# A change to a kernel

A Trainium2 kernel in raw Bass. Each change is traced through the code before it is run; then its result is given, and at the end why.

## The inputs

From the reference program:

~~~python
kernel_name = 'mk_adaln_d2_jaxref_r8_6ab921'
~~~

The reference program's inputs, by name, type and shape:

~~~text
L0_attn_x: float32 [8, 512, 128]
L0_attn_Wp: float32 [128, 32]
L0_attn_bp: float32 [32]
L0_attn_Wo: float32 [32, 128]
L0_attn_bo: float32 [128]
L0_attn_log_neg_lambdas: float32 [2, 16]
L0_attn_B_param: float32 [2, 16]
L0_attn_C_param: float32 [2, 16, 16]
L0_attn_ln_gamma: float32 [128]
L0_attn_ln_beta: float32 [128]
L0_ffn_w1_w: float32 [512, 128]
L0_ffn_w1_s: float32 [512]
L0_ffn_w2_w: float32 [512, 128]
L0_ffn_w2_s: float32 [512]
L0_ffn_h1_w: float32 [512, 512]
L0_ffn_h1_s: float32 [512]
L0_ffn_h2_w: float32 [512, 512]
L0_ffn_h2_s: float32 [512]
L0_ffn_w3_w: float32 [128, 512]
L0_ffn_w3_s: float32 [128]
L0_c: float32 [8, 128]
L0_wmod: float32 [128, 768]
L1_attn_Wq: float32 [128, 1024]
L1_attn_Wk: float32 [128, 1024]
L1_attn_Wv: float32 [128, 256]
L1_attn_Wo: float32 [256, 128]
L1_attn_Wg: float32 [128, 8]
L1_attn_bg: float32 [8]
L1_attn_Wog: float32 [128, 256]
L1_ffn_W1: float32 [128, 512]
L1_ffn_b1: float32 [512]
L1_ffn_A1: float32 [3, 128, 8]
L1_ffn_B1: float32 [3, 8, 512]
L1_ffn_R1: float32 [128, 3]
L1_ffn_W2: float32 [512, 128]
L1_ffn_b2: float32 [128]
L1_ffn_A2: float32 [3, 512, 8]
L1_ffn_B2: float32 [3, 8, 128]
L1_ffn_R2: float32 [512, 3]
L1_c: float32 [8, 128]
L1_wmod: float32 [128, 768]
~~~

## The kernel

This version passes the check below. Parts that the changes do not touch are left out, as marked.

~~~python
from contextlib import ExitStack
import concourse.bass as bass
from concourse import mybir
F32 = mybir.dt.float32
F32R = mybir.dt.float32r
I32 = mybir.dt.int32
I16 = mybir.dt.int16
ACT = mybir.ActivationFunctionType
ALU = mybir.AluOpType
AX_X = mybir.AxisListType.X
P = 128
B = 8
S = 512
T = S // P
D = 128
SD = 32
NH = 8
DV = 32
HV = NH * DV
# ... lines 20 to 23 left out
ER = E * R
AR = ER + E
DK = 128
C = P // 2
NC = S // C
Q = S // 2
LN_EPS = 1e-5
GATE_NORM = 16.0
GLO = 32
W1, W2, H1, H2, W3 = 0, 512, 1024, 3072, 5120
WCOLS = 5632
VO, F1 = 0, 512
VCOLS = 1024
C_IDENT = 0
C_WP = C_IDENT + P
C_SCALE = C_WP + SD
C_GAMMA = C_SCALE + 4 * KH
C_BETA, C_W3S, C_BO, COLS = C_GAMMA + 1, C_GAMMA + 2, C_GAMMA + 3, C_GAMMA + 4
R_B, R_BP, R_LAM, R_C = 0, 1, 2, 3
R_WO = R_C + 2 * SD
ROWS = R_WO + D
L_WO = 0
L_AR1 = L_WO + 2 * D
L_WAR2 = L_AR1 + AR
L_BG = L_WAR2 + KH * (D + AR)
L1COLS = L_BG + 1
SA, CA, GA, SB, CB, GB = range(6)
def build(nc, d, out):
    with ExitStack() as ctx:
# ... lines 53 to 60 stand in the diff
        r["neg_half"] = sb("neg_half", [P, T])
        r["mod"] = sb("mod", [P, 2, 4, B])
        r["gain_ffn0"] = sb("gain_ffn0", [P, B])
        r["l1"] = sb("l1", [P, L1COLS])
        r["wo"] = r["l1"][:, L_WO:L_WO + 2 * D].rearrange("p (q n) -> p q n", q=2)
        r["ar1"] = r["l1"][:, L_AR1:L_AR1 + AR]
        r["war2"] = r["l1"][:, L_WAR2:L_BG].rearrange("p (k n) -> p k n", k=KH)
        r["gate_bias"] = sb("gate_bias", [P, 1])
        r["wg"] = sb("wg", [P, GLO])
        r["cut"], r["start"] = [sb(f"cut{n}", [P, P]) for n in range(2)], sb("start", [P, P])
        r["ahead"], r["cut_saved"] = ctx.enter_context(nc.semaphore("ahead")), ctx.enter_context(nc.semaphore("first_cut_saved"))
        r["ones"] = sb("ones", [P, P])
        with ExitStack() as layer0:
            def sb0(name, shape):
                return layer0.enter_context(nc.sbuf_tensor(name, shape, F32))
            r["gain_attn0"], r["bias_attn0"] = sb0("gain_attn0", [P, B, D]), sb0("bias_attn0", [P, B, D])
            r["ssm_u"] = sb0("ssm_u", [2 * SD, S])
            for name, shape in (("out", [P, T, D]), ("hT", [P, S]), ("state", [P, S]), ("zn", [P, T, D])):
                r[f"ssm_{name}"] = [sb0(f"ssm_{name}{s}", shape) for s in range(2)]
        r["v_hi"] = sb("v_hi", [P, VCOLS], F32R)
        r["v_lo"] = sb("v_lo", [P, VCOLS], F32R)
        r["m_hi"] = sb("m_hi", [P, NH, P], F32R)
        r["m_lo"] = sb("m_lo", [P, NH, P], F32R)
        r["b1s"] = sb("b1s", [3 * GLO, HID], F32R)
        r["b2s"] = sb("b2s", [3 * GLO, D], F32R)
        r["gain_attn1"] = sb("gain_attn1", [P, B, D])
        r["gain_ffn1"] = sb("gain_ffn1", [P, B, D])
        r["h_split"] = [[sb(f"h_{q}{s}", [P, S], F32R) for q in ("hi", "lo")] for s in range(2)]
        r["h_full"] = [sb(f"h_full{s}", [P, S]) for s in range(2)]
        r["norm_out"] = [sb(f"norm_out{s}", [P, S]) for s in range(2)]
        psum = [ctx.enter_context(nc.psum_tensor(f"bank{n}", [P, S], F32)) for n in range(8)]
        with ExitStack() as block0:
            def sb0(name, shape, dt=F32):
                return block0.enter_context(nc.sbuf_tensor(name, shape, dt))
# ... lines 95 to 118 left out
def over(ap, axis, shape):
    return ap.unsqueeze(axis).broadcast_to(shape)
# ... lines 121 to 130 left out
def steps(eng, first, step):
    first()
# ... lines 133 to 141 left out
def norm_buffers(sb, sem, tag, slots):
# ... lines 143 to 149 left out
    } for s in range(slots)]
def norm_moments(dve, r, n, i, tile):
    for t in range(T):
        ins = dve.bn_stats(n["stats"][:, t, :], tile(t))
    ins.then_inc(n["stats_ready"], 1)
    wait_apart(dve, r, n["stats_ready"], i + 1)
    for t in range(T):
        ins = dve.bn_aggr(n["mv"][:, t, :], n["stats"][:, t, :])
    ins.then_inc(n["moments_ready"], 1)
def norm_rstd(pool, r, n, i):
    wait_apart(pool, r, n["moments_ready"], i + 1)
    pool.tensor_scalar(n["var"][:, :], n["mv"][:, :, 1], LN_EPS, None, ALU.add).then_inc(n["var_ready"], 1)
    pool.wait_ge(n["var_ready"], i + 1)
    pool.tensor_tensor(n["rstd"][:, :], n["var"][:, :], r["neg_half"][:, :], ALU.pow).then_inc(n["rstd_ready"], 1)
def norm_apply(dve, n, i, tile):
    dve.wait_ge(n["rstd_ready"], i + 1)
    for t in range(T):
        ins = dve.tensor_scalar(n["out"][:, t, :], tile(t), n["mv"][:, t, 0:1], n["rstd"][:, t:t + 1], ALU.subtract, ALU.mult)
    ins.then_inc(n["ready"], 1)
def flip(pe, bank, src, r):
    for t in range(T):
        ins = pe.transpose(bank[:, t * P:(t + 1) * P], src(t), r["ident"][:, :])
    return ins
def modulate(act, r, dst, bank, layer, kind, b):
# ... lines 174 to 181 stand in the diff
    return mm
def value_mm(pe, ps, r, h, k):
    for t in (2 * k, 2 * k + 1):
        c = slice(t * P, (t + 1) * P)
        o = (t % 2) * HV
        mm = split_mm(pe, ps[:, o:o + HV], [x[:, c] for x in h], (r["v_hi"][:, VO:VO + HV], r["v_lo"][:, VO:VO + HV]), True, True)
    return mm
def cut_gates(act, r, cut, ps):
    ps, bias = by_chunk(ps[:, 0:P]), r["gate_bias"][:, 0:1]
# ... lines 191 to 198 stand in the diff
    CUTS = (0, 1024, 1792, 2560, 3328, 4096, 4864, WCOLS)
    PIECES = len(CUTS) - 1
    PARTS = (0, 1024, 3328, 4864, WCOLS)
    PART = (0, 1, 1, 1, 2, 2, 3)
    SUMS = len(PARTS) - 1
    STRIPS = 2 * SD
    SPREAD = ("gain_attn0", "bias_attn0", "gain_attn1", "gain_ffn1")
    SPREADS = [(0, 0), (1, 0), (0, 1), (1, 1), (2, 0), (2, 1), (3, 0), (3, 1)]
    SOON = [(0, SA), (0, CA), (0, GA)]
    LATER = [(0, SB), (0, CB), (1, SA), (1, CA), (1, SB), (1, CB), (1, GA), (1, GB), (0, GB)]
    TILES = [(s, 0, m) for s in range(SLOTS) for m in range(KH)] + [(s, k, m) for k in (1, 2) for s in range(SLOTS) for m in range(KH)]
    N = len(TILES)
    N0 = SLOTS * KH
    with ExitStack() as ctx:
        def sb(name, shape, dt=F32):
            return ctx.enter_context(nc.sbuf_tensor(name, shape, dt))
        def within(stack):
            return lambda name, shape, dt=F32: stack.enter_context(nc.sbuf_tensor(name, shape, dt))
        sem = ctx.enter_context(Signals(nc))
        slots = range(SLOTS)
        def pair(name, shape, dt=F32, alloc=sb):
            return [alloc(f"{name}{s}", shape, dt) for s in slots]
        gate_mag, gate_sgn, gate_col = sb("gate_mag", [P, 4 * B]), sb("gate_sgn", [P, 4 * B]), sb("gate_col", [P, 4 * B])
# ... lines 222 to 224 left out
        rows = sb("rows", [STRIPS, ROWS])
# ... lines 226 to 235 left out
        ffn_out = [r["h_full"][s][:, :].rearrange("p (t n) -> p t n", t=T) for s in slots]
        hf = pair("ffn_h", [P, S])
        h, gate = r["h_split"], r["norm_out"]
        full = [sb(f"ffn_full{m}", [P, S]) for m in range(4)]
# ... lines 240 to 242 left out
        hid0 = [[sb(f"ffn_g0_{q}{s}", [P, KH, S], F32R) for q in ("hi", "lo")] for s in slots]
        with ExitStack() as early:
            cT, scT, wmod = within(early)("cT", [P, 2, B]), within(early)("scT", [P, 2, B]), within(early)("wmod", [P, 2, 6, D])
        hid1 = [[sb(f"ffn_g1_{q}{s}", [P, KH, S], F32R) for q in ("hi", "lo")] for s in slots]
        hid = [[hid0[s], hid1[s]] for s in slots]
# ... lines 248 to 252 left out
        m_raw = v_raw[:, 0:NH * P]
        b12 = sb("b12", [3 * GLO, HID + D + 1])
        stage = sb("stage", [P, (NH + 2) * P])
# ... lines 256 to 353 left out
        def piece(k):
            return slice(CUTS[k], CUTS[k + 1])
# ... lines 356 to 359 left out
        with nc.Block() as block:
            @block.sync
            def _(sp):
                def load_x(p):
                    src = d["x"][2 * p:2 * p + 2].rearrange("b (t p) n -> p b t n", p=P)
                    sp.dma_start(r["x"][:, 2 * p:2 * p + 2, :, :], src).then_inc(loaded_x[1 + p], 16)
                def load_w(k):
                    at = slice(PARTS[k], PARTS[k + 1])
                    sp.dma_start(w_raw[:, at], d["w_all"][:, at]).then_inc(loaded_w[k], 16)
                sp.dma_start(rows[:, :], d["rows"]).then_inc(loaded_rows, 16)
                sp.dma_start(cT[:, :, :], d["cT"]).then_inc(loaded_cond, 16)
                sp.dma_start(wmod[:, 0, 0:3, :], d["wmod"][:, 0, 0:3, :]).then_inc(loaded_soon, 16)
                sp.dma_start(r["cols"][:, :], d["cols"]).then_inc(loaded_cols, 16)
# ... lines 373 to 376 left out
                sp.dma_start(wmod[:, 0, 3:6, :], d["wmod"][:, 0, 3:6, :]).then_inc(loaded_later, 16)
                sp.dma_start(wmod[:, 1, :, :], d["wmod"][:, 1, :, :]).then_inc(loaded_later, 16)
                load_x(2)
                load_x(3)
                sp.dma_start(r["wg"][:, :], d["wg"]).then_inc(loaded_keep, 16)
                sp.dma_start(r["l1"][:, :], d["l1"]).then_inc(loaded_keep, 16)
                sp.wait_ge(updated, B)
                sp.dma_start(wqT[:, :, :], d["WqT"]).then_inc(loaded_qk, 16)
                sp.dma_start(wkT[:, :, :], d["WkT"]).then_inc(loaded_qk, 16)
                sp.dma_start(v_raw[:, :], d["v_all"]).then_inc(loaded_l1, 16)
                sp.dma_start(b12[:, :], d["B12"]).then_inc(loaded_l1, 16)
                sp.wait_ge(cut_ready, 1)
                save_cut(sp, r, 0, r["cut_saved"])
            @block.vector
            def _(dve):
# ... lines 392 to 416 left out
                def apply(n, b, dst):
                    dve.wait_ge(n["rstd_ready"], b + 1)
                    for t in range(T):
                        ins = dve.tensor_scalar(dst[:, t, :], x_of(b)[:, t, :], n["mv"][:, b, t, 0:1], n["rstd"][:, b, t:t + 1], ALU.subtract, ALU.mult)
# ... lines 421 to 425 left out
                def modulations(k0, k1, ps):
                    src = ps[:, 0:(k1 - k0) * B].rearrange("p (k b) -> p k b", b=B)
                    dst = r["mod"][:, :, :, :].rearrange("p l k b -> p (l k) b")
                    for one in range(2):
                        dve.tensor_scalar(dst[:, k0 + one:k1:2, :], src[:, one:k1 - k0:2, :], float(one), None, ALU.add).then_inc(mod_ready, 1)
                def gates(k0, k1, ps, at):
                    g = ps[:, at * B:(at + k1 - k0) * B]
                    here = slice(k0 * B, k1 * B)
# ... lines 434 to 451 left out
                def scan(p):
# ... lines 453 to 455 left out
                    dve.tensor_tensor_scan(state[p % 2][0:STRIPS, :], lam_col[:, 0:1].broadcast_to([STRIPS, S]), u[:, :], 0.0, ALU.mult, ALU.add).then_inc(scanned, 1)
# ... lines 457 to 468 left out
                def update(b):
                    z = zn[b % 2]
                    dve.wait_ge(znormed, b - 1)
                    dve.tensor_tensor(z[:, :, :], z[:, :, :], over(r["gain_attn0"][:, b, :], 1, [P, T, D]), ALU.mult).then_inc(gained, 1)
# ... lines 473 to 501 left out
                def prepare():
                    for b in slots:
# ... lines 504 to 514 left out
                    dve.tensor_tensor(b_gap[:, :], rows[:, R_BP:R_BP + 1], bank("gap", 0)[0:STRIPS, 0:1], ALU.subtract).then_inc(gap_ready, 1)
                    dve.wait_ge(gap_ready, 1)
                    dve.tensor_tensor(b_bias[:, :], b_gap[:, :], rows[:, R_B:R_B + 1], ALU.mult).then_inc(bias_ready, 1)
                    dve.wait_ge(cleared, 3)
                    for s in slots:
                        at = slice(s * SD, (s + 1) * SD)
# ... lines 521 to 559 left out
                for i in range(PAIRS):
                    e = 2 * i + 2
                    layer0(i)
                    for j in range(N0, N):
# ... lines 564 to 577 left out
                        if i == 3:
# ... lines 579 to 587 left out
                            if j == 16:
                                lo = slice(2 * GLO, 3 * GLO)
# ... lines 590 to 595 left out
            def _(pool):
# ... lines 597 to 603 left out
                def add_bias(b):
# ... lines 605 to 609 left out
                    pool.tensor_tensor(x_of(b), x_of(b), over(r["bias_attn0"][:, b, :], 1, [P, T, D]), ALU.add).then_inc(biased, 1)
                pool.memset(r["neg_half"][:, :], -0.5).then_inc(r["set_up"], 1)
                pool.memset(r["ones"][:, :], 1.0).then_inc(ones_set, 1)
                for s in slots:
# ... lines 614 to 616 left out
                for b in slots:
# ... lines 618 to 642 left out
                for b in slots:
                    rescale_shift(n_att, b)
                for b in slots:
                    pool.wait_ge(att_h_ready, b + 1)
                    pool.tensor_tensor(h[b][1][:, :], r["h_full"][b][:, :], h[b][0][:, :].bitcast(F32), ALU.subtract).then_inc(att_h_low, 1)
                for tile in (*r["cut"], r["start"]):
                    pool.memset(tile[:, :], 0.0).then_inc(blank, 1)
            @block.scalar
            def _(act):
# ... lines 652 to 676 left out
                def bring_u(p):
# ... lines 678 to 680 left out
                    act.activation(u[:, :], bank("u", p)[0:STRIPS, :], ACT.Identity, scale=rows[:, R_B:R_B + 1], bias=b_bias[:, 0:1]).then_inc(u_ready, 1)
                def spread(k):
                    v, half = SPREADS[k]
                    act.wait_ge(mm, full_at("spread", k))
                    dst = r[SPREAD[v]][:, 4 * half:4 * half + 4, :].rearrange("p b n -> p (b n)")
                    act.copy(dst, bank("spread", k)[:, :]).then_inc(spread_ready, 1)
# ... lines 687 to 689 left out
                def sum_piece(k):
                    act.wait_ge(loaded_w[k], 16)
                    at = slice(PARTS[k], PARTS[k + 1])
# ... lines 693 to 726 left out
                def prepare():
                    for b in slots:
                        act.dma_start(r["x"][:, b, :, :], d["x"][b].rearrange("(t p) n -> p t n", p=P)).then_inc(loaded_x[b], 16)
                    act.wait_ge(loaded_rows, 16)
                    act.activation(lam_col[:, :], rows[:, R_LAM:R_LAM + 1], ACT.Sigmoid).then_inc(lam_ready, 1)
# ... lines 732 to 770 left out
                for i in range(PAIRS):
                    e = 2 * i + 2
                    layer0(i)
                    for j in range(N0, N):
# ... lines 775 to 794 left out
                        if i == 3:
# ... lines 796 to 801 left out
                            if j in (11, 12):
# ... lines 803 to 805 left out
                                act.mul(m_raw[:, k * S:(k + 1) * S], bank("qk", k)[:, :], DK ** -0.5).then_inc(m_copied, 1)
# ... lines 807 to 825 left out
                cut_gates(act, r, r["cut"][0], bank("alpha", 0))[0].then_inc(cut_ready, 1)
                bring_y(B - 1)
            @block.tensor
            def _(pe):
# ... lines 830 to 839 left out
                def project(claim, p):
                    ps = claim(pe, "u", p)
                    for s in slots:
# ... lines 843 to 845 left out
                def z(claim, b):
# ... lines 847 to 849 left out
                    for t in range(T):
                        c = slice(t * P, (t + 1) * P)
# ... lines 852 to 854 left out
                def spread(claim, k):
# ... lines 856 to 858 left out
                    for q in range(4):
                        col = spread_col[:, v, 4 * half + q:4 * half + q + 1].broadcast_to([P, P])
                        ins = pe.matmul(ps[:, q * P:(q + 1) * P], col, r["ident"][:, :], start=True, stop=True)
                    ins.then_inc(mm, 1)
                def vectors(claim, at, which):
                    ps = claim(pe, "mod", at)
                    for k, (layer, kind) in enumerate(which):
                        ins = pe.matmul(ps[:, k * B:(k + 1) * B], wmod[:, layer, kind, :], scT[:, layer, :], start=True, stop=True)
# ... lines 867 to 888 left out
                def prepare(claim):
# ... lines 890 to 896 left out
                    pe.matmul(ps[0:STRIPS, 0:D], rows[0:SD, R_C:R_C + STRIPS], rows[0:SD, R_WO:R_WO + D], start=True, stop=True).then_inc(mm, 1)
                    pe.wait_ge(loaded_cols, 16)
                    ps = claim(pe, "gap", 0)
                    for s in slots:
                        ins = pe.matmul(ps[s * SD:(s + 1) * SD, 0:1], r["wp"][:, :], r["cols"][:, C_BO:C_BO + 1], start=True, stop=True)
                    ins.then_inc(mm, 1)
                    for b in slots:
# ... lines 904 to 1027 left out
def attention_lora(nc, r, psum, out_ap):
    SLOTS = 2
# ... lines 1030 to 1033 left out
    GROUPS = 2
    PER = NH // GROUPS
    KEEP = 3
# ... lines 1037 to 1039 left out
    PAIRS = NH // 2
# ... lines 1041 to 1043 left out
    STATE_CHUNKS = (slice(0, 3, 2), slice(1, 4, 2), slice(5, 6), slice(4, 7, 2))
    LINKS = LATE - 1
    with ExitStack() as ctx:
        def sb(name, shape, dt=F32):
            return ctx.enter_context(nc.sbuf_tensor(name, shape, dt))
        sem = ctx.enter_context(Signals(nc))
        slots = range(SLOTS)
        def pair(name, shape, dt=F32):
            return [sb(f"att_{name}{s}", shape, dt) for s in slots]
# ... lines 1053 to 1057 left out
        qT = pair("qT", [P, NH, S])
        v = pair("v", [P, T, HV])
        og = pair("og", [P, 2, S])
        cum = pair("cum", [P, P])
        ends, total = pair("ends", [P, NC, NH]), pair("total", [P, NC, NH])
        wide = pair("wide", [P, 2, S])
        prob = [sb(f"att_prob{m}", [P, PER, Q]) for m in range(KEEP)]
# ... lines 1065 to 1067 left out
        inner, outer = pair("inner", [P, 2, S]), pair("outer", [P, 2, S])
        wo = pair("wo", [P, 2, D])
        eyes = psum[RING]
        stats_ready, moments_ready, var_ready = sem("att_stats_ready"), sem("att_moments_ready"), sem("att_var_ready")
        rstd_ready, neg_ready, shift_ready, normed = sem("att_rstd_ready"), sem("att_neg_ready"), sem("att_shift_ready"), sem("att_normed")
        def flat(ap):
            return ap.rearrange("p a n -> p (a n)")
        def tokens(ap):
            return ap.rearrange("p (t n) -> p t n", t=T)
        out = [tokens(r["norm_out"][0][:, :]), htok[0][:, :, :]]
        hid = [qT[0][:, s * KH:(s + 1) * KH, :] for s in slots]
        zT = [[sb(f"lora_zT{k}{s}", [3 * GLO, S], F32R)[:, :] for s in slots] for k in range(2)]
        stack = [[tokens(flat(home[:, :, :])[:, k * T * 3 * GLO:(k + 1) * T * 3 * GLO]) for home in (wide[0], og[0])] for k in range(2)]
        upd, res = ([tokens(flat(home[:, :, :])[:, s * S:(s + 1) * S]) for s in slots] for home in (v[0], vw[0]))
        SMALL = (1, E, E, 1, 1, E, ER)
        def small(k, s):
            at, views = (2 * k + s) * T * sum(SMALL), []
            for width in SMALL:
                views.append(flat(state[0][:, :, :])[:, at:at + T * width])
                at += T * width
            return [view if width == 1 else tokens(view) for view, width in zip(views, SMALL)]
        top, shifted, expo, den, inv, share, zg = zip(*(zip(*(small(k, s) for s in slots)) for k in range(2)))
        eyes_set = sem("att_eyes_set")
        ring_mm = sem("att_ring_mm")
        h_ready, h_high, h_low = sem("att_h_ready"), sem("att_h_high"), sem("att_h_low")
        q_ready, v_ready, og_ready, htok_ready = sem("att_q_ready"), sem("att_v_ready"), sem("att_og_ready"), sem("att_htok_ready")
# ... lines 1094 to 1100 stand in the diff
        wo_ready, added = sem("att_wo_ready"), sem("att_added")
        def pair_sems(name):
            return [sem(f"lora_{name}{k}") for k in range(2)]
        stack_cleared, stack_set = sem("lora_stack_cleared"), sem("lora_stack_set")
        top_ready, shifted_ready, expo_ready, den_ready = pair_sems("top_ready"), pair_sems("shifted_ready"), pair_sems("expo_ready"), pair_sems("den_ready")
        inv_ready, share_ready, zg_ready, z_high, z_low, zT_ready = pair_sems("inv_ready"), pair_sems("share_ready"), pair_sems("zg_ready"), pair_sems("z_high"), pair_sems("z_low"), pair_sems("zT_ready")
        lora_mm, hid_ready, scaled, res_ready, stored = sem("lora_mm"), sem("lora_hid_ready"), sem("lora_scaled"), sem("lora_res_ready"), pair_sems("stored")
        end_ready = sem("lora_end_ready")
        def step_uses(b):
            n, p = b + 1 < B, b > 0
            uses = [("score", b, 0), ("score", b, 1)] + [("alpha", b + 1, 0)] * n
            uses += [("q", b, k) for k in range(AHEAD, NH)] + [("og", b, 0), ("og", b, 1)]
            uses += [("v", b + 1, 0), ("v", b + 1, 1)] * n
            uses += [("state", b, q) for q in range(4)] + [("score", b, 2), ("score", b, 3), ("inside", b, 0), ("inside", b, 1)]
            uses += [("y", b - 1, 0)] * p
            if n:
                uses += [("q", b + 1, k) for k in range(AHEAD)] + [("inside", b, 2), ("inside", b, 3), ("cross", b, 0)]
                uses += [("total", b + 1, 0), ("flip", b + 2, 0), ("htok", b + 1, 0), ("cross", b, 1)]
            else:
                uses.append(("ranks", 0, 0))
            return uses
        def lora_uses():
            hid_home, early_home = [2, 3], [4, 5]
# ... lines 1124 to 1160 left out
        class Claims:
            def __init__(self):
                self.made = GIVEN
            def __call__(self, pe, *use):
# ... lines 1165 to 1167 left out
                if held:
                    what, b, k = held[-1]
                    signal, count = {
                        "flip": (h_high, b - 1), "alpha": (start_ready, b), "v": (v_ready, 2 * b + k + 1),
                        "q": (q_ready, b * NH + k + 1),
                        "score": (prob_ready, b * PAIRS + k + 1), "og": (og_ready, 2 * b + k + 1),
                        "htok": (htok_ready, b + 1), "total": (total_ready, b + 1),
# ... lines 1175 to 1189 left out
        def by_head(ap):
            return ap.rearrange("p (h n) -> p h n", h=NH)
        def half_of(ap, u):
            return ap.rearrange("p (t u n) -> p t u n", u=2, n=C)[:, :, u, :]
        def half_rows(u):
            return slice(u * C, (u + 1) * C)
        def group(b, k):
            return prob[(b * GROUPS + k // PER) % KEEP]
        with nc.Block() as block:
            @block.vector
            def _(dve):
                def moments(b):
                    s = b % 2
                    if b >= 4:
                        dve.wait_ge(shift_ready, b - 3)
                    for t in range(T):
                        ins = dve.bn_stats(stats[s][:, t, :], x_tile(b, t))
                    ins.then_inc(stats_ready, 1)
                    dve.wait_ge(stats_ready, b - 1)
                    for t in range(T):
                        ins = dve.bn_aggr(mv[s][:, t, :], stats[s][:, t, :])
                    ins.then_inc(moments_ready, 1)
                def cumulate(b):
                    s = b % 2
# ... lines 1214 to 1220 stand in the diff
                    own = over(r["ident"][:, :].rearrange("p (t n) -> p t n", n=GLO)[:, :, 0:NH], 2, [P, T, 2, NH])
# ... lines 1222 to 1228 stand in the diff
                    dve.tensor_tensor_scan(w, w, eyes[:, :], 0.0, ALU.mult, ALU.add).then_inc(decay_ready, 1)
                def weigh(b, j):
                    g, half = j // 2, j % 2
                    if half == 0:
                        dve.wait_ge(decay_ready, b * PAIRS + 2 * (g + 1))
                        dve.wait_ge(vw_ready, b * NH + (g + 1) * PER)
                    dve.wait_ge(ring_mm, full("score", b, j))
                    ps = bank("score", b, j)[:, :].rearrange("p (e n) -> p e n", e=PER)
                    w = group(b, g * PER)[:, :, half * P:(half + 1) * P]
                    dve.tensor_tensor(w, ps, w, ALU.mult).then_inc(prob_ready, 1)
                def states(b):
                    s = b % 2
                    dve.wait_ge(total_ready, b + 1)
                    dve.wait_ge(fresh_ready, 4 * b + 4)
                    for m in range(1, LATE):
                        if m > 1:
                            dve.wait_ge(state_ready, LINKS * b + m - 1)
                        dve.tensor_tensor(by_head(grown[:, :]), by_head(state[s][:, m - 1, :]), over(total[s][:, m, :], 2, [P, NH, DV]), ALU.mult).then_inc(grown_ready, 1)
                        dve.wait_ge(grown_ready, LINKS * b + m)
                        dve.tensor_tensor(state[s][:, m, :], grown[:, :], state[s][:, m, :], ALU.add).then_inc(state_ready, 1)
                        if m == 3 and b:
                            add(b - 1)
                def across(b, q):
# ... lines 1252 to 1258 stand in the diff
                    dve.tensor_tensor(x_of(b), x_of(b), bank("y", b, 0)[:, :], ALU.add).then_inc(added, 1)
                def route(b, k):
                    s = b % 2
                    if b < 2 and k == 0:
                        dve.wait_ge(stack_set, 2 * b + 2)
                    dve.wait_ge(ring_mm, full("e", b, 1) if k else full("down", b, 0))
                    for t0, t1 in SPANS[k]:
                        ins = dve.tensor_reduce(top[k][s][:, t0:t1], gates_of(b, k, t0, t1)[:, :, ER:AR], AX_X, ALU.max)
                    ins.then_inc(top_ready[k], 1)
                    dve.wait_ge(top_ready[k], b + 1)
                    for t0, t1 in SPANS[k]:
                        ins = dve.tensor_tensor(shifted[k][s][:, t0:t1, :], gates_of(b, k, t0, t1)[:, :, ER:AR], over(top[k][s][:, t0:t1], 2, [P, t1 - t0, E]), ALU.subtract)
                    ins.then_inc(shifted_ready[k], 1)
                    dve.wait_ge(expo_ready[k], b + 1)
                    dve.tensor_reduce(den[k][s], expo[k][s], AX_X, ALU.add).then_inc(den_ready[k], 1)
                    dve.wait_ge(den_ready[k], b + 1)
                    dve.reciprocal(inv[k][s], den[k][s]).then_inc(inv_ready[k], 1)
                    dve.wait_ge(inv_ready[k], b + 1)
                    dve.tensor_tensor(share[k][s], expo[k][s], over(inv[k][s], 2, [P, T, E]), ALU.mult).then_inc(share_ready[k], 1)
                    dve.wait_ge(share_ready[k], b + 1)
                    for t0, t1 in SPANS[k]:
                        z = gates_of(b, k, t0, t1)[:, :, 0:ER].rearrange("p t (e n) -> p t e n", e=E)
                        g = zg[k][s][:, t0:t1, :].rearrange("p t (e n) -> p t e n", e=E)
                        ins = dve.tensor_tensor(g, z, over(share[k][s][:, t0:t1, :], 3, [P, t1 - t0, E, R]), ALU.mult)
# ... lines 1283 to 1285 left out
                    dve.tensor_copy(parts[:, :, 0:3:2, 0:ER].bitcast(F32R), over(zg[k][s], 2, [P, T, 2, ER])).then_inc(z_high[k], 1)
                    dve.wait_ge(z_high[k], b + 1)
                    dve.tensor_tensor(parts[:, :, 1, 0:ER], zg[k][s], parts[:, :, 0, 0:ER], ALU.subtract).then_inc(z_low[k], 1)
                def route_end(q):
                    b, k, s = LAST, 1, LAST % 2
                    at, done = slice(2 * q, 2 * q + 2), LAST + 1 + q
# ... lines 1292 to 1295 left out
                    dve.tensor_tensor(shifted[k][s][:, at, :], z[:, :, ER:AR], over(top[k][s][:, at], 2, [P, 2, E]), ALU.subtract).then_inc(shifted_ready[k], 1)
# ... lines 1297 to 1301 left out
                    dve.tensor_tensor(share[k][s][:, at, :], expo[k][s][:, at, :], over(inv[k][s][:, at], 2, [P, 2, E]), ALU.mult).then_inc(share_ready[k], 1)
                    dve.wait_ge(share_ready[k], done)
                    g = zg[k][s][:, at, :]
                    dve.tensor_tensor(g.rearrange("p t (e n) -> p t e n", e=E), z[:, :, 0:ER].rearrange("p t (e n) -> p t e n", e=E), over(share[k][s][:, at, :], 3, [P, 2, E, R]), ALU.mult).then_inc(zg_ready[k], 1)
                    dve.wait_ge(zg_ready[k], done)
                    parts = stack[k][s].rearrange("p t (q n) -> p t q n", q=3)[:, at, :, :]
                    dve.tensor_copy(parts[:, :, 0:3:2, 0:ER].bitcast(F32R), over(g, 2, [P, 2, 2, ER])).then_inc(z_high[k], 1)
                    dve.wait_ge(z_high[k], done)
                    dve.tensor_tensor(parts[:, :, 1, 0:ER], g, parts[:, :, 0, 0:ER], ALU.subtract).then_inc(z_low[k], 1)
                def scale_end(q):
                    s = LAST % 2
                    at = slice(2 * q, 2 * q + 2)
# ... lines 1314 to 1317 left out
                    dve.tensor_tensor(upd[s][:, at, :], y, r["gain_ffn1"][:, LAST:LAST + 1, :].broadcast_to([P, 2, D]), ALU.mult).then_inc(scaled, 1)
# ... lines 1319 to 1323 left out
                def scale(b):
# ... lines 1325 to 1328 left out
                    g = r["gain_ffn1"][:, b:b + 1, :].broadcast_to([P, 2, D])
# ... lines 1330 to 1332 left out
                dve.tensor_tensor(by_chunk(eyes[:, :]), over(r["ident"][:, 0:C], 1, [P, NC, C]), over(r["ident"][:, C:P], 1, [P, NC, C]), ALU.add).then_inc(eyes_set, 1)
# ... lines 1334 to 1375 left out
            def _(pool):
# ... lines 1377 to 1392 left out
                def decay_v(b, k):
# ... lines 1394 to 1397 left out
                    hs = slice(k * DV, (k + 1) * DV)
                    last = by_chunk(group(b, k)[:, k % PER, :])[:, :, C - 1:C]
                    pool.tensor_tensor(vw[s][:, :, hs], v[s][:, :, hs], last.broadcast_to([P, T, DV]), ALU.mult).then_inc(vw_ready, 1)
                def gain(b):
# ... lines 1402 to 1404 left out
                    pool.tensor_tensor(wo[s][:, :, :], r["wo"], over(r["gain_attn1"][:, b, :], 1, [P, 2, D]), ALU.mult).then_inc(wo_ready, 1)
                def join(b):
# ... lines 1407 to 1410 left out
                    pool.tensor_tensor(outer[s][:, :, C:S], outer[s][:, :, C:S], inner[s][:, :, C:S], ALU.add).then_inc(summed, 1)
                    pool.tensor_tensor(outer[s][:, :, 0:C], inner[s][:, :, 0:C], og[s][:, :, 0:C], ALU.mult)
                def gate(b):
                    s = b % 2
                    pool.wait_ge(summed, b + 1)
                    pool.tensor_tensor(outer[s][:, :, C:S], outer[s][:, :, C:S], og[s][:, :, C:S], ALU.mult).then_inc(gated, 1)
# ... lines 1417 to 1434 left out
                for k in range(PER):
                    decay_v(0, k)
                for b in range(B):
                    if SLOTS <= b + 1:
                        low_h(b + 1)
                    for k in range(PER, NH):
                        decay_v(b, k)
                    gain(b)
                    if b:
                        gate(b - 1)
                    if b == LAST:
                        clear_stack(0)
                        clear_stack(1)
                    rescale(b + 2)
                    if b < LAST:
                        for k in range(PER):
                            decay_v(b + 1, k)
                        join(b)
                low_h(B + 1)
                join(LAST)
                rescale(B + 2)
                gate(LAST)
                for b in range(1, B):
                    if b + 1 < B:
                        low_h(B + b + 1)
                    if b + 2 < B:
                        rescale(B + b + 2)
                    finish(b - 1)
                finish(LAST)
            @block.sync
# ... lines 1465 to 1494 stand in the diff
                    save_cum(b)
                    spread_cum(b)
                    if b:
                        spread_cut(b, 1)
                def tokens_out(b, t0, t1):
                    return out_ap[b].rearrange("(t p) n -> p t n", p=P)[:, t0:t1, :]
                for b in range(LAST):
                    sp.wait_ge(res_ready, b + 1)
                    sp.dma_start(tokens_out(b, 0, T), res[b % 2]).then_inc(stored[b % 2], 16)
                sp.wait_ge(res_ready, LAST + 1)
                sp.dma_start(tokens_out(LAST, 0, 2), res[LAST % 2][:, 0:2, :]).then_inc(stored[LAST % 2], 16)
                sp.wait_ge(end_ready, 1)
                sp.dma_start(tokens_out(LAST, 2, T), res[LAST % 2][:, 2:T, :]).then_inc(stored[LAST % 2], 16)
                sp.wait_ge(stored[0], 16 * (B // 2))
                sp.wait_ge(stored[1], 16 * (B // 2 + 1))
            @block.scalar
            def _(act):
                def normalise(b):
                    s = b % 2
                    act.wait_ge(shift_ready, b - 1)
                    if b == B + 1:
                        act.wait_ge(ring_mm, full("state", LAST - 1, 3))
                    elif b > B + 1:
                        act.wait_ge(ring_mm, full("flip", b - 2, 0))
                    elif b > SLOTS:
                        act.wait_ge(ring_mm, full("flip", b - 1, 0))
                    dst = out[s if b >= B else 0]
                    for t in range(T):
                        ins = act.activation(dst[:, t, :], x_tile(b, t), ACT.Identity, scale=rstd[s][:, t:t + 1], bias=shift[s][:, t:t + 1])
                    ins.then_inc(normed, 1)
                def bring_full(b):
                    act.wait_ge(ring_mm, full("flip", b, 0))
                    modulate(act, r, hT[b % 2][:, :], bank("flip", b, 0)[:, :], 1, 2 * (b >= B), b % B).then_inc(h_ready, 1)
                def bring_high(b):
                    modulate(act, r, h[b % 2][0][:, :], bank("flip", b, 0)[:, :], 1, 2 * (b >= B), b % B).then_inc(h_high, 1)
                def bring_h(b):
                    bring_full(b)
                    bring_high(b)
                def exps(b, k):
                    act.wait_ge(shifted_ready[k], b + 1)
                    act.activation(expo[k][b % 2], shifted[k][b % 2], ACT.Exp).then_inc(expo_ready[k], 1)
                def ranks(b, k):
                    act.wait_ge(ring_mm, full("ranks", b, k))
                    act.copy(zT[k][b % 2], bank("ranks", b, k)[0:3 * GLO, :]).then_inc(zT_ready[k], 1)
                def relu(b, m):
                    act.wait_ge(ring_mm, full("hid", b, m))
                    act.activation(hid[b % 2][:, m, :], bank("hid", b, m)[:, :], ACT.Relu).then_inc(hid_ready, 1)
# ... lines 1542 to 1550 stand in the diff
                    first.then_inc(start_ready, 1)
                def values(b):
                    s = b % 2
                    if b >= 2:
                        act.wait_ge(vw_ready, (b - 1) * NH)
                    for k in range(2):
                        if b:
                            act.wait_ge(ring_mm, full("v", b, k))
                        else:
                            act.wait_ge(r["ahead"], k + 1)
                        act.copy(v[s][:, 2 * k:2 * k + 2, :].rearrange("p c n -> p (c n)"), bank("v", b, k)[:, :]).then_inc(v_ready, 1)
                def query(b, k):
                    act.wait_ge(ring_mm, full("q", b, k))
                    act.copy(qT[b % 2][:, k, :], bank("q", b, k)[:, :]).then_inc(q_ready, 1)
                def out_gates(b):
                    s = b % 2
                    if b >= 2:
                        act.wait_ge(gated, b - 1)
                    for q in range(2):
                        act.wait_ge(ring_mm, full("og", b, q))
                        act.activation(og[s][:, q, :], bank("og", b, q)[:, :], ACT.Sigmoid).then_inc(og_ready, 1)
                def keep_total(b):
                    s = b % 2
# ... lines 1574 to 1576 left out
                    act.copy(total[s][:, :, :].rearrange("p c n -> p (c n)"), bank("total", b, 0)[:, 0:NC * NH]).then_inc(total_ready, 1)
# ... lines 1578 to 1586 left out
                def keep_inner(b, g):
                    if b >= 2:
                        act.wait_ge(gated, b - 1)
                    for u in range(2):
                        act.wait_ge(ring_mm, full("inside", b, 2 * g + u))
                        src = bank("inside", b, 2 * g + u)[:, 0:Q].rearrange("p (t n) -> p t n", n=C)
# ... lines 1593 to 1599 left out
                for b in range(LAST):
                    gates(b + 1)
                    for k in range(AHEAD, NH):
# ... lines 1603 to 1614 left out
                for k in range(AHEAD, NH):
# ... lines 1616 to 1652 left out
                for q in range(2):
                    half = slice(2 * q * P, (2 * q + 2) * P)
                    act.wait_ge(ring_mm, full("ranks", LAST, 2 * q + 1))
                    act.copy(zT[1][LAST % 2][:, half], bank("ranks", LAST, 2 * q + 1)[0:3 * GLO, half]).then_inc(zT_ready[1], 1)
            @block.tensor
            def _(pe):
# ... lines 1659 to 1679 left out
                def out_gates(b):
                    for q in range(2):
                        ps = claim(pe, "og", b, q)
                        at = slice(VO + HV + q * P, VO + HV + (q + 1) * P)
# ... lines 1684 to 1687 left out
                def totals(b):
                    pe.wait_ge(ends_ready, b + 1)
                    ps = claim(pe, "total", b, 0)
                    pe.matmul(ps[:, 0:NC * NH], r["ones"][:, :], ends[b % 2][:, :, :].rearrange("p c n -> p (c n)"), start=True, stop=True).then_inc(ring_mm, 1)
                def score(b, j):
                    s, g, half = b % 2, j // 2, j % 2
                    heads = slice(g * PER, (g + 1) * PER)
                    pe.wait_ge(q_ready, b * NH + heads.stop)
                    ps = claim(pe, "score", b, j)[:, :].rearrange("p (e t n) -> p e t n", e=PER, n=C)
                    for t in range(2):
                        for u in range(2):
                            at = (2 * half + t) * P + u * C
                            mm = pe.matmul(ps[half_rows(u), :, t, :], hT[s][:, at:at + C], qT[s][:, heads, at:at + C], start=True, stop=True)
                    mm.then_inc(ring_mm, 1)
                def inside(b, g):
# ... lines 1703 to 1706 left out
                    for t in range(T):
                        for u in range(2):
                            for e in range(PER):
                                k = g * PER + e
                                mm = pe.matmul(ps[u][e * DV:(e + 1) * DV, t * C:(t + 1) * C], v[s][half_rows(u), t, k * DV:(k + 1) * DV], group(b, k)[half_rows(u), e, t * C:(t + 1) * C], start=True, stop=True)
                            if t == T - 1:
                                mm.then_inc(ring_mm, 1)
                def states(b):
                    s = b % 2
                    pe.wait_ge(htok_ready, b + 1)
                    pe.wait_ge(vw_ready, (b + 1) * NH)
                    ps = [claim(pe, "state", b, q) for q in range(4)]
                    for m in range(LATE):
                        t, u = m // 2, m % 2
                        at = STATE_SLOT[m] * HV
                        mm = pe.matmul(ps[STATE_BANK[m]][:, at:at + HV], htok[s][half_rows(u), t, :], vw[s][half_rows(u), t, :], start=True, stop=True)
                        if m in (2, 3, 5, 6):
                            mm.then_inc(ring_mm, 1)
                def cross(b, q):
                    s = b % 2
                    pe.wait_ge(q_ready, b * NH + (q + 1) * PER)
                    pe.wait_ge(fresh_ready, 4 * b + 1)
                    ps = claim(pe, "cross", b, q)
                    for m in range(1, NC):
                        if m > 1:
                            pe.wait_ge(state_ready, LINKS * b + m - 1)
                        cc = slice(m * C, (m + 1) * C)
                        for e in range(PER):
                            k = q * PER + e
                            mm = pe.matmul(ps[e * DV:(e + 1) * DV, cc], state[s][:, m - 1, k * DV:(k + 1) * DV], qT[s][:, k, cc], start=True, stop=True)
                    mm.then_inc(ring_mm, 1)
                def output(b):
# ... lines 1739 to 1742 left out
                    for t in range(T):
                        c = slice(t * P, (t + 1) * P)
# ... lines 1745 to 1755 left out
                def flip_ranks(b, k):
                    pe.wait_ge(z_low[k], b + 1)
                    ps = claim(pe, "ranks", b, k)
                    for t in range(T):
                        mm = pe.transpose(ps[0:3 * GLO, t * P:(t + 1) * P], stack[k][b % 2][:, t, :], r["ident"][:, :])
                    mm.then_inc(ring_mm, 1)
                def layer1(b, m):
                    if m == 0:
                        pe.wait_ge(h_low, B + b - 1)
                    at = slice(F1 + m * P, F1 + (m + 1) * P)
# ... lines 1766 to 1789 left out
                for b in range(B):
# ... lines 1791 to 1795 left out
                    for k in range(AHEAD, NH):
# ... lines 1797 to 1843 left out
                for q in range(2):
                    pe.wait_ge(z_low[1], LAST + 1 + q)
                    ps = claim(pe, "ranks", LAST, 2 * q + 1)
                    for t in (2 * q, 2 * q + 1):
                        mm = pe.transpose(ps[0:3 * GLO, t * P:(t + 1) * P], stack[1][LAST % 2][:, t, :], r["ident"][:, :])
# ... lines 1849 to 1854 left out
def kernel(**inputs):
# ... lines 1856 to 1864 left out
    wg = np.zeros((D, GLO), np.float32)
    wg[:, :NH] = a["L1_attn_Wg"]
    b12 = np.zeros((3 * GLO, HID + D + 1), np.float32)
    b12[:, HID + D] = 1
    for q in range(3):
        rows = slice(q * GLO, q * GLO + ER)
        b12[rows, :HID], b12[rows, HID:HID + D] = a["L1_ffn_B1"].reshape(ER, HID), a["L1_ffn_B2"].reshape(ER, D)
        b12[rows, HID + D] = 1.0 / R
        if q != 1:
            b12[q * GLO + ER, :HID], b12[q * GLO + ER, HID:HID + D] = a["L1_ffn_b1"], a["L1_ffn_b2"]
# ... lines 1875 to 1877 left out
    for h in range(2):
        at = slice(h * SD // 2, (h + 1) * SD // 2)
# ... lines 1880 to 1884 left out
    for t in range(T):
        bg[t * GLO:t * GLO + NH] = col(a["L1_attn_bg"])
    WAR2 = np.concatenate([a["L1_ffn_W2"], A2, a["L1_ffn_R2"]], 1)
    arrays = {
# ... lines 1889 to 1895 left out
        "rows": np.tile(np.concatenate([
# ... lines 1897 to 1901 left out
        "WqT": a["L1_attn_Wq"].reshape(D, NH, DK).transpose(2, 1, 0),
        "WkT": a["L1_attn_Wk"].reshape(D, NH, DK).transpose(2, 1, 0),
# ... lines 1904 to 1909 left out
    for name, x in arrays.items():
        x = np.ascontiguousarray(x)
        given[f"in_{name}"] = x
        d[name] = nc.dram_tensor(f"in_{name}", x.shape, _mybir.dt.from_np(x.dtype), kind="ExternalInput").ap()
    out = nc.dram_tensor("out", (B, S, D), _mybir.dt.float32, kind="ExternalOutput").ap()
# ... lines 1915 to 1917 left out
~~~

## The check

Each version is built for the chip and then run in the instruction-level simulator with its race detector on. The run must end, and the outputs must be finite and agree with the reference within bounds. A version can fail by a data race, a semaphore race, a deadlock, NaN or inf, wrong values, a read of memory that it has not written, or a refusal by the build. The simulator fills memory that was never written with NaN and refuses most reads of bytes that still belong to an earlier tile.

## Change 1, to the kernel above

~~~diff
--- before.py
+++ after.py
@@ -53,8 +53,8 @@
         def sb(name, shape, dt=F32):
             return ctx.enter_context(nc.sbuf_tensor(name, shape, dt))
         r = {"set_up": ctx.enter_context(nc.semaphore("set_up"))}
-        r["cut_rows"] = nc.dram_tensor("cut_rows", (B, NH, 2, Q), F32, kind="Internal").ap()
-        r["cum_rows"] = nc.dram_tensor("cum_rows", (B, NH, S), F32, kind="Internal").ap()
+        r["cut_rows"] = nc.dram_tensor("cut_rows", (B, 2, GLO, Q), F32, kind="Internal").ap()
+        r["cum_rows"] = nc.dram_tensor("cum_rows", (B, GLO, S), F32, kind="Internal").ap()
         r["x"] = sb("x", [P, B, T, D])
         r["cols"] = sb("cols", [P, COLS])
         r["ident"] = r["cols"][:, C_IDENT:C_IDENT + P]
@@ -174,8 +174,6 @@
     return act.activation(dst, bank, ACT.Identity, scale=r["mod"][:, layer, kind + 1, bass.ds(b, 1)], bias=r["mod"][:, layer, kind, bass.ds(b, 1)])
 def by_chunk(ap):
     return ap.rearrange("p (c n) -> p c n", n=C)
-def gate_rows(t):
-    return slice(t * GLO, t * GLO + NH)
 def gate_mm(pe, ps, r, hT):
     for t in range(T):
         mm = pe.matmul(ps[t * GLO:(t + 1) * GLO, 0:P], r["wg"][:, :], hT[:, t * P:(t + 1) * P], start=True, stop=True)
@@ -191,8 +189,9 @@
     return (act.activation(by_chunk(cut[:, :])[:, :, 1:C], ps[:, :, 1:C], ACT.Sigmoid, scale=1.0 / GATE_NORM, bias=bias),
             act.activation(by_chunk(r["start"][:, :])[:, :, 0:1], ps[:, :, 0:1], ACT.Sigmoid, scale=1.0 / GATE_NORM, bias=bias))
 def save_cut(sp, r, b, saved):
-    for t in range(T):
-        sp.dma_start(r["cut_rows"][b, :, :, t * C:(t + 1) * C], by_chunk(r["cut"][b % 2][gate_rows(t), :])).then_inc(saved, 16)
+    for u in range(2):
+        rows = r["cut_rows"][b, u].rearrange("g (t n) -> t g n", n=C)
+        sp.dma_start(rows, r["cut"][b % 2][:, u * C:(u + 1) * C]).then_inc(saved, 16)
 def front(nc, d, r, psum):
     SLOTS = 2
     PAIRS = B // SLOTS
@@ -1094,7 +1093,7 @@
         cut_ready, start_ready, cut_saved = sem("att_cut_ready"), sem("att_start_ready"), sem("att_cut_saved")
         cum_ready, cum_saved = sem("att_cum_ready"), sem("att_cum_saved")
         spread_in = [[sem(f"att_spread_in{m}{q}") for q in range(2)] for m in range(KEEP)]
-        ends_ready, total_ready, wide_ready = sem("att_ends_ready"), sem("att_total_ready"), sem("att_wide_ready")
+        ends_ready, total_ready, wide_ready = sem("att_ends_ready"), sem("att_total_ready"), [sem(f"att_wide_ready{s}") for s in slots]
         decay_ready, prob_ready, vw_ready = sem("att_decay_ready"), sem("att_prob_ready"), sem("att_vw_ready")
         fresh_ready, state_ready, grown_ready = sem("att_fresh_ready"), sem("att_state_ready"), sem("att_grown_ready")
         inner_ready, outer_ready, summed, gated = sem("att_inner_ready"), sem("att_outer_ready"), sem("att_summed"), sem("att_gated")
@@ -1214,7 +1213,7 @@
                     if b:
                         dve.wait_ge(start_ready, b)
                     if b >= 2:
-                        dve.wait_ge(cum_saved, 16 * T * (b - 1))
+                        dve.wait_ge(cum_saved, 16 * (b - 1))
                     dve.tensor_tensor_scan(cum[s][:, :], r["cut"][s][:, :], r["start"][:, :], 0.0, ALU.mult, ALU.add).then_inc(cum_ready, 1)
                     dve.wait_ge(cum_ready, b + 1)
                     last = over(by_chunk(cum[s][:, :])[:, :, C - 1:C], 1, [P, T, 2, NH])
@@ -1222,7 +1221,7 @@
                     dve.tensor_tensor(ends[s][:, :, :].rearrange("p (t u) n -> p t u n", u=2), last, own, ALU.mult).then_inc(ends_ready, 1)
                 def scan(b, j):
                     n, q = b * GROUPS + j // 2, j % 2
-                    dve.wait_ge(spread_in[n % KEEP][q], 32 * (n // KEEP + 1))
+                    dve.wait_ge(spread_in[n % KEEP][q], 16 * (n // KEEP + 1))
                     if n == 0:
                         dve.wait_ge(eyes_set, 1)
                     w = prob[n % KEEP][:, 2 * q:2 * q + 2, :].rearrange("p e n -> p (e n)")
@@ -1252,7 +1251,7 @@
                     s = b % 2
                     dve.wait_ge(ring_mm, full("cross", b, q))
                     if q == 0:
-                        dve.wait_ge(wide_ready, 16 * NH * (b + 1))
+                        dve.wait_ge(wide_ready[s], 32 * (b // 2 + 1))
                     dve.tensor_tensor(outer[s][:, q, C:S], bank("cross", b, q)[:, C:S], wide[s][:, q, C:S], ALU.mult).then_inc(outer_ready, 1)
                 def add(b):
                     dve.wait_ge(ring_mm, full("y", b, 0))
@@ -1465,30 +1464,31 @@
             def _(sp):
                 def save_cum(b):
                     sp.wait_ge(cum_ready, b + 1)
-                    for t in range(T):
-                        sp.dma_start(r["cum_rows"][b, :, t * P:(t + 1) * P], cum[b % 2][gate_rows(t), :]).then_inc(cum_saved, 16)
-                    sp.wait_ge(cum_saved, 16 * T * (b + 1))
+                    sp.dma_start(r["cum_rows"][b].rearrange("g (t n) -> t g n", n=P), cum[b % 2][:, :]).then_inc(cum_saved, 16)
+                    sp.wait_ge(cum_saved, 16 * (b + 1))
                 def spread_cut(b, g):
                     n = b * GROUPS + g
                     if n >= KEEP:
                         sp.wait_ge(ring_mm, full("inside", (n - KEEP) // GROUPS, 2 * ((n - KEEP) % GROUPS) + 1))
                     for q in range(2):
-                        for u in range(2):
-                            heads = r["cut_rows"][b, g * PER + 2 * q:g * PER + 2 * q + 2, u, :]
-                            sp.dma_start(prob[n % KEEP][half_rows(u), 2 * q:2 * q + 2, :], over(heads, 0, [C, 2, Q])).then_inc(spread_in[n % KEEP][q], 16)
+                        first = g * PER + 2 * q
+                        heads = r["cut_rows"][b, :, first:first + 2, :].rearrange("u h n -> u (h n)")
+                        dst = prob[n % KEEP][:, 2 * q:2 * q + 2, :].rearrange("p h n -> p (h n)")
+                        sp.dma_start(dst, over(heads, 1, [2, C, S])).then_inc(spread_in[n % KEEP][q], 16)
                 def spread_cum(b):
                     if b >= 2:
                         sp.wait_ge(outer_ready, 2 * (b - 1))
-                    for k in range(NH):
-                        rows = slice(k % PER * DV, (k % PER + 1) * DV)
-                        sp.dma_start(wide[b % 2][rows, k // PER, C:S], r["cum_rows"][b, k:k + 1, C:S].broadcast_to([DV, S - C])).then_inc(wide_ready, 16)
+                    for q in range(2):
+                        heads = r["cum_rows"][b, q * PER:(q + 1) * PER, C:S]
+                        dst = wide[b % 2][:, q, C:S]
+                        sp.dma_start(dst, over(heads, 1, [PER, DV, S - C])).then_inc(wide_ready[b % 2], 16)
                 for b in range(B):
                     if b:
                         sp.wait_ge(cut_ready, b)
                         save_cut(sp, r, b, cut_saved)
-                        sp.wait_ge(cut_saved, 16 * T * b)
+                        sp.wait_ge(cut_saved, 32 * b)
                     else:
-                        sp.wait_ge(r["cut_saved"], 16 * T)
+                        sp.wait_ge(r["cut_saved"], 32)
                     spread_cut(b, 0)
                     if b == 0:
                         spread_cut(b, 1)
@@ -1542,9 +1542,9 @@
                 def gates(b):
                     act.wait_ge(ring_mm, full("alpha", b, 0))
                     if b > 2:
-                        act.wait_ge(cut_saved, 16 * T * (b - 2))
+                        act.wait_ge(cut_saved, 32 * (b - 2))
                     elif b == 2:
-                        act.wait_ge(r["cut_saved"], 16 * T)
+                        act.wait_ge(r["cut_saved"], 32)
                     act.wait_ge(cum_ready, b)
                     made, first = cut_gates(act, r, r["cut"][b % 2], bank("alpha", b, 0))
                     made.then_inc(cut_ready, 1)
~~~

### Trace

Step 1. The hunks in order.
- DRAM tensors: `cut_rows` goes from (8, 8, 2, 256) to (8, 2, 32, 256). `cum_rows` goes from (8, 8, 512) to (8, 32, 512).
- `gate_rows` is removed.
- `save_cut`: four DMAs of 8 rows become two DMAs of 128 partitions, one per half `u`. `saved` gains 32 instead of 64.
- `wide_ready` becomes a list of two semaphores, one per slot.
- `cumulate`: the `cum_saved` wait falls from 64(b-1) to 16(b-1).
- `scan`: the `spread_in` wait falls from 32 to 16 per use.
- `across`: it waits `wide_ready[s]` at 32(b//2+1).
- SP queue: `save_cum` is one DMA, `spread_cut` one per `q`, `spread_cum` one per `q`. The save waits become 32b and 32.
- ACT `gates`: waits of 32(b-2) and 32.

Step 2. Layout of `save_cut`. The source `r["cut"][b % 2][:, u * C:(u + 1) * C]` is [128, 64]. Its partition is p = t*32+g, because `gate_mm` writes `ps[t * GLO:(t + 1) * GLO, 0:P]`. The destination `"g (t n) -> t g n"` with n=64 is [4, 32, 64], with steps 64, 256 and 1. Walked in order, element (t, g, n) meets partition 32t+g, column 64u+n. So `cut_rows[b,u,g,64t+n]` holds what the old tensor held at [b,g,u,64t+n]. For t=3, g=7, u=1, n=63 that is partition 103, column 127, on both versions. The values agree.

Step 3. Are rows g=8..31 of `cut` defined? They are now read for the first time by a DMA. `wg` is [128, 32], built from `np.zeros((D, GLO)...)`, so each matmul writes 32 output partitions and four of them fill 128. `cut_gates` then activates `by_chunk(cut[:, :])[:, :, 1:C]` on all partitions. Column 0 of each chunk comes from `pool.memset(tile[:, :], 0.0)`, over the whole tile. The ordering of that memset before the gates lies in lines left out, but the old DMA also read column 0 of each chunk and depended on it too. No unwritten byte is found here.

Step 4. `spread_cut`. `cut_rows[b, :, first:first + 2, :]` is [2, 2, 256]. The head step is 256 and the run is 256, so `(h n)` is one run of 512. `over(heads, 1, [2, C, S])` gives [2, 64, 512] with a zero step in the middle. The destination is [128, 512], contiguous per partition: two adjacent heads of `prob`. Partition 64u+i receives half u, which is what `half_rows(u)` received before. For g=1, q=1, first=6: heads 6 and 7 go to `prob[..., 2:4, :]`. That is right. The repeats are on the source only, which the Trainium skill's DMA page permits; the destination names each element once.

Step 5. `save_cum` and `spread_cum`. The DRAM view with n=128 is [4, 32, 128] against `cum` [128, 128], so `cum_rows[b,g,128t+n]` = cum[32t+g, n]. `cum` is written whole by `dve.tensor_tensor_scan(cum[s][:, :], r["cut"][s][:, :], r["start"][:, :], ...)`, so every row is finite. `spread_cum` reads heads 4q..4q+3, columns 64:512, as [4, 32, 448], into `wide[:, q, C:S]` [128, 448]. Partition 32e+j takes head 4q+e; the old code sent k=4q+e to rows 32e..32e+31 at `k // PER`. Same.

Step 6. Are the operands legal for a DMA? In all three cases one side has the partitions as 128 and the DRAM side as 4x32 or 2x64. The SBUF side takes its partition from dim 0 alone and its later dims stay inside the row, so the mis-addressing rule on partition steps is not met. The skill picks the engine count from both sides' slowest dims separately, so unequal dims are something the hardware serves: gcd of 128 and 4 gives k=4, of 128 and 2 gives k=2. With k=2, `spread_cut` has about 64 rows per engine, far below 65,535 descriptors. Element counts match: 8192, 65536, 16384 and 57344. Whether the builder demands equal shapes instead of equal counts is not stated; this remains the open risk.

Step 7. Save semaphores for `cut`. For b=0, `save_cut` adds 2*16=32 to `r["cut_saved"]`, and SP waits 32, the full sum. For b=1, `cut_saved` reaches 32 and the wait is 32*1; for b=7 it reaches 224 and the wait is 224. SP waits after each pair, so pairs never mix. ACT at b=2 needs save 0: wait 32 on `r["cut_saved"]`. At b=3 it needs save 1: `32 * (b - 2)` = 32. At b=7 it needs save 5: 160. Each is a total that only complete pairs can reach, because the next pair is issued after SP's own wait.

Step 8. `cum_saved`. There is one DMA per b, and SP waits 16(b+1) before `spread_cum(b)`, so the DRAM read follows the landed write. DVE at b=2 rewrites `cum[0]` after 16*(1)=16, which is save 0. At b=7 it waits 96, which is saves 0..5. Correct slot each time.

Step 9. `spread_in[m][q]`. Use n adds 16. For n=0,1,2 the wait is 16; n=3 gives 32; n=15 gives 16*6=96, and slot 0 has uses 0,3,6,9,12,15, six of them. Could the DMA of n=3 fill the count of n=0? Its issue follows `full("inside", 0, 1)`, and `inside` consumes `group(0, k)`, which `weigh` and `scan` wrote after the first wait. The PE waits that tie `inside` to those products are in lines left out, and the change does not touch them. The `prob` bytes guarded by that wait are the same ones as before.

Step 10. `wide_ready[s]`. Each b adds 32 to slot b%2. The waits are b=0: 32 on slot 0; b=1: 32 on slot 1; b=2: 64; b=7: 128 on slot 1, after uses 1,3,5,7. Can b=2's DMAs reach slot 0 before b=0's wait passes? `spread_cum(2)` waits `outer_ready` 2, and those increments come from `across(0, 0)` and `across(0, 1)`, behind that wait. For q=1 no new wait stands, but q=0's wait already demands both DMAs. Batches b and b+1 now count on different semaphores, so they cannot fill each other's total.

Step 11. Two DMAs in flight together: the `u` saves write separate regions `[b,u]`; the `q` spreads write separate columns of `prob` and `wide`. Different b use different DRAM rows. No overlap.

Step 12. Names and space. `slots` is defined before the new list. The printed attention semaphores come to about 72, with one added; the total including the front's is not printed but grows by one. SBUF is unchanged. `gate_rows` has no remaining printed user, and the only printed wait on `wide_ready` was changed.

Step 13. No ordering, count or layout fault is found. The riskiest new access is the source `over(heads, 1, [2, C, S])` against a [128, 512] destination. Its element order is right, and its data is closed by `sp.wait_ge(cut_saved, 32 * b)`. The leftover doubt is a builder check on unequal DMA shapes. The forecast is a pass.

Verdict before the run: it passes the check (chance of passing: 82 in 100).

### Result

The version passed the check. It also gave the right result on a Trainium2 chip.

## Why change 1 passed

A near version failed with a semaphore race:

~~~text
SemaphoreRace: DVE (I-4244) waits for semaphore $132 att_wide_ready >= 32, which can be met by SP (I-5501) (incremented it to 16), SP (I-5502) (incremented it to 32) and also by SP (I-5512) (incremented it to 48), SP (I-5513) (incremented it to 64): on hardware the wait may pass after either.
~~~

From that version to this one:

~~~diff
--- before.py
+++ after.py
@@ -1094,5 +1094,5 @@
         cum_ready, cum_saved = sem("att_cum_ready"), sem("att_cum_saved")
         spread_in = [[sem(f"att_spread_in{m}{q}") for q in range(2)] for m in range(KEEP)]
-        ends_ready, total_ready, wide_ready = sem("att_ends_ready"), sem("att_total_ready"), sem("att_wide_ready")
+        ends_ready, total_ready, wide_ready = sem("att_ends_ready"), sem("att_total_ready"), [sem(f"att_wide_ready{s}") for s in slots]
         decay_ready, prob_ready, vw_ready = sem("att_decay_ready"), sem("att_prob_ready"), sem("att_vw_ready")
         fresh_ready, state_ready, grown_ready = sem("att_fresh_ready"), sem("att_state_ready"), sem("att_grown_ready")
@@ -1252,5 +1252,5 @@
                     dve.wait_ge(ring_mm, full("cross", b, q))
                     if q == 0:
-                        dve.wait_ge(wide_ready, 32 * (b + 1))
+                        dve.wait_ge(wide_ready[s], 32 * (b // 2 + 1))
                     dve.tensor_tensor(outer[s][:, q, C:S], bank("cross", b, q)[:, C:S], wide[s][:, q, C:S], ALU.mult).then_inc(outer_ready, 1)
                 def add(b):
@@ -1482,5 +1482,5 @@
                         heads = r["cum_rows"][b, q * PER:(q + 1) * PER, C:S]
                         dst = wide[b % 2][:, q, C:S]
-                        sp.dma_start(dst, over(heads, 1, [PER, DV, S - C])).then_inc(wide_ready, 16)
+                        sp.dma_start(dst, over(heads, 1, [PER, DV, S - C])).then_inc(wide_ready[b % 2], 16)
                 for b in range(B):
                     if b:
~~~

The easiest place to break was the count on the semaphore for the `wide` loads. `spread_cum(b)` waits on `outer_ready` only under `if b >= 2`, so SP can issue the two DMAs of batch 1 before DVE has passed its wait for batch 0. The near version counted both batches on one semaphore. Its message shows the wait for 32 being met by SP I-5501 and I-5502 (to 16, 32) and also by I-5512 and I-5513 (to 48, 64), likely batches 0 and 1.

Here `.then_inc(wide_ready[b % 2], 16)` separates neighbours, and `32 * (b // 2 + 1)` is the slot's full total. Batch 2 reuses slot 0 only after `sp.wait_ge(outer_ready, 2 * (b - 1))`. That needs both `across(0, q)` instructions, which follow DVE's wait.

The deciding rule is in the message, and the Trainium skill's DMA page agrees: DMAs of different slots that are in flight together, before the wait has passed, must not share a counter if later completions can fill the earlier count in place of the ones it waits for. The two DMAs of one batch may share one, because the wait asks for their full sum.

The kernel before the change also used one `wide_ready`, at `16 * NH * (b + 1)`, with the same `if b >= 2`. It passed, yet no printed wait separates its batches 0 and 1. What protected it is not shown; its sharing is safe if batch 1's increments are ordered after the wait or after the increments of batch 0.

The trace in hindsight. The forecast was right. Step 10 decided it: slots for neighbouring batches, and `outer_ready` before a slot is reused. Its numbers hold on recount: 32, 32, 64, then 128 for b=7.

Step 6 is false in "In all three cases": there are four DMA forms (`save_cut`, `spread_cut`, `save_cum`, `spread_cum`), as its own four element counts show.

Step 9 left the PE waits behind `inside` to left-out lines, and step 3 did the same for the memset's order. The simulator pass settles these for the checker, along with the step 6 doubt about unequal DMA shapes. The correct chip run shows that this version ran right there, without proving each ordering.

To carry over. When DMAs are merged or recounted on a semaphore, check for each wait whether the next batch can be issued both before it passes and before the increments it counts have all arrived; if so, and if the later completions can fill the count in place of the ones it waits for, give each in-flight slot its own semaphore and tie slot reuse to the consumer.
